# Three-layer graph network with relational messages, a gated cell and MLP

A Trainium2 kernel in raw Bass, and a series of changes to it. Each change is traced through the code, then its result is given.

The kernel sorts edges into 832 chunks of 128 slots, 52 groups of 16, each chunk belonging to one of 50 node tiles of 125 rows. In each of four passes gpsimd gathers source rows by the indices staged in `idx_st`, the tensor engine multiplies them by one-hot matrices into the four banks `ps`, and the vector engine adds each product into `acc` at the tile's offset. Two groups behind the gathers, a dense stage reads a finished tile of `acc` and runs it through transposes, matmuls and activations, with SP moving rows to and from DRAM. Counting semaphores such as `s_idx`, `s_rows`, `s_hot`, `s_sum`, `s_acc0` and `s_acc` order the engines, with thresholds computed from layer, group and chunk. If any tile's chunks end too late for the pipelined stage, a second loop under the flag `late` does every tile again.

## The inputs

The reference program's inputs, by name, type and shape:

~~~text
x: float32 [6250, 256]
src: int32 [100000]
dst: int32 [100000]
edge_type_2: int32 [100000]
L0_gnn_mask_embed: float32 [256]
L0_gnn_Wl: float32 [3, 256, 256]
L0_gnn_Wr: float32 [3, 256, 256]
L0_gnn_b: float32 [3, 256]
L0_gnn_gamma: float32 [3, 256]
L0_gnn_beta: float32 [3, 256]
L0_gnn_rmean: float32 [3, 256]
L0_gnn_rvar: float32 [3, 256]
L1_gnn_W_rel: float32 [2, 256, 256]
L1_gnn_b_rel: float32 [2, 256]
L1_gnn_W_ih: float32 [1024, 256]
L1_gnn_b_ih: float32 [1024]
L1_gnn_b_hh: float32 [1024]
L1_gnn_W1: float32 [128, 256]
L1_gnn_b1: float32 [128]
L1_gnn_W2: float32 [128, 128]
L1_gnn_b2: float32 [128]
L1_gnn_W3: float32 [256, 128]
L1_gnn_b3: float32 [256]
~~~

## The kernel

This version passes the check below. Parts that the changes do not touch are left out, as marked.

~~~python
from contextlib import ExitStack
import concourse.bass as bass
from concourse import mybir
F32 = mybir.dt.float32
I32 = mybir.dt.int32
ALU = mybir.AluOpType
ACT = mybir.ActivationFunctionType
N, E, D = 6250, 100000, 256
P = 128
KD = D // P
TN = 125
TILES = N // TN
EP, EC = 125, E // 125
GROUP = 16
HALF = GROUP // 2
CHUNKS = -(-(E // P + TILES) // GROUP) * GROUP
GROUPS = CHUNKS // GROUP
BLOCKS = -(-CHUNKS // P)
CP = BLOCKS * P
LEAD = GROUPS - TILES
W = D + 1
CROW = CP // 2
PS = 4
LAYERS = 3
EPS = 1e-5
SRC_BITS = 13
DST_SHIFT, REL_SHIFT = SRC_BITS, 2 * SRC_BITS
BIG = float(1 << 20)
XB = 5
assert TN * TILES == N and EP * EC == E and CHUNKS * P >= E + TILES * P and LEAD >= 1
HOOKS = {0: (3, 6), 2: (2, 4, 8, 10, 13), 3: (2, 4, 8, 10, 12)}
def gnn(nc, x, src, dst, rel, mask_embed, Wl, Wr, b, gamma, beta, rmean, rvar,
        WrelT, b_rel, WihT, b_ih, b_hh, W1T, b1, W2T, b2, W3T, b3, out):
    ctx = ExitStack()
    with ctx:
        ctx.enter_context(nc.allow_non_contiguous_dma(reason="bias columns and row ends: a few elements"))
        def sb(name, shape, dt=F32):
            return ctx.enter_context(nc.sbuf_tensor(name, shape, dt))
        def sem(name):
            return ctx.enter_context(nc.semaphore(name))
        rec_dram = nc.dram_tensor("rec_dram", (E + P,), I32, kind="Internal").ap()
        slot_dram = nc.dram_tensor("slot_dram", (CP * P,), I32, kind="Internal").ap()
        H = [nc.dram_tensor(f"h{i}_dram", (N, D), F32, kind="Internal").ap() for i in range(LAYERS)]
        X1 = nc.dram_tensor("x1_dram", (N, D), F32, kind="Internal").ap()
        MSG = nc.dram_tensor("msg_dram", (2 * N, D), F32, kind="Internal").ap()
# ... lines 46 to 117 left out
        slot0 = sb("slot0", [EP, TILES])
        belong = acc[0:TILES, 0:CP]
        first = acc[0:TILES, CP:2 * CP]
        u_rel = acc[:, 2 * CP:3 * CP].bitcast(I32)
        u_f = acc[:, 3 * CP:6 * CP].rearrange("p (k c) -> p k c", k=3)
        e_scan = u_f[0:EP, 0, 0:EC]
        pos_f = u_f[0:EP, 1, 0:EC]
# ... lines 125 to 148 left out
        N_WTS = len(weights)
        N_CONST = 16
        def bank(name):
            return ctx.enter_context(nc.psum_tensor(name, [P, 512], F32))
        ps = [bank(f"ps{i}") for i in range(PS)]
        pA, pB, pC, pD = bank("pA"), bank("pB"), bank("pC"), bank("pD")
        s_const = sem("s_const")
# ... lines 156 to 169 left out
        s_pos = sem("s_pos")
        s_run = sem("s_run")
        s_chunks = sem("s_chunks")
        s_scan = sem("s_scan")
        s_scan_pe = sem("s_scan_pe")
        s_unp = sem("s_unp")
        s_turn = sem("s_turn")
        s_x = [sem("s_x0"), sem("s_x1")]
        s_lnstat = sem("s_lnstat")
        s_lnsq = sem("s_lnsq")
        s_lnr = sem("s_lnr")
        s_lnh = sem("s_lnh")
        s_h0 = [sem("s_h00"), sem("s_h01")]
        s_mask = sem("s_mask")
        s_bn = sem("s_bn")
        s_bnsq = sem("s_bnsq")
        s_table = sem("s_table")
        s_held_v = sem("s_held_v")
        s_held_s = sem("s_held_s")
        s_held_g = sem("s_held_g")
        s_idx = sem("s_idx")
        s_rows = [sem(f"s_rows{u}") for u in range(GROUP)]
        s_hot = sem("s_hot")
        s_sum = sem("s_sum")
        s_acc0 = sem("s_acc0")
        s_acc = sem("s_acc")
        def dense_sems(n):
            names = ("loaded", "xloaded", "deg", "res", "scaled", "tr", "trc", "z", "new", "stored", "stored2",
                     "var", "sd", "rstd", "norm", "trh", "trhc", "y1", "y1c", "y2", "y2c",
                     "gates", "gatec", "cell", "cellt", "hid", "w1", "w1c", "w2", "w2c")
            return {k: sem(f"s_{n}_{k}") for k in names}
        S_IN = dense_sems("in")
        S_LATE = dense_sems("late")
        block = ctx.enter_context(nc.Block())
        BASE = {L: L * TILES for L in range(LAYERS + 1)}
        def sp_dense(sp, L, t, S):
            rw = bass.ds(t * TN, TN)
            n = BASE[L]
            if L < LAYERS:
                sp.dma_start(ht[0:TN, :], H[L][rw, :]).then_inc(S["loaded"], 16)
            else:
                sp.dma_start(xt[0:TN, :], X1[rw, :]).then_inc(S["loaded"], 16)
            if L == LAYERS - 1:
                sp.dma_start(xt[0:TN, :], x[rw, :]).then_inc(S["xloaded"], 16)
            if L < LAYERS - 1:
                sp.wait_ge(S["new"], t + (n + 1))
                sp.dma_start(H[L + 1][rw, :], hn[0:TN, :]).then_inc(S["stored"], 16)
                sp.wait_ge(S["stored"], t * 16 + 16 * (n + 1))
            elif L == LAYERS - 1:
                sp.wait_ge(S["new"], t + (n + 1))
                sp.dma_start(X1[rw, :], x1t[0:TN, :]).then_inc(S["stored"], 16)
                sp.wait_ge(S["y2c"], t + 1)
                sp.wait_ge(S["stored"], t * 16 + 16 * (n + 1))
                sp.dma_start(MSG.rearrange("(r n) d -> n r d", r=2)[rw, :, :], msg[0:TN, :, :])\
                    .then_inc(S["stored2"], 16)
                sp.wait_ge(S["stored2"], t * 16 + 16)
            else:
                sp.wait_ge(S["new"], t + (n + 1))
                sp.dma_start(out[rw, :], hn[0:TN, :]).then_inc(S["stored"], 16)
                sp.wait_ge(S["stored"], t * 16 + 16 * (n + 1))
        def dve_scale(v, L, t, S):
            n = BASE[L]
            a = acc[0:TN, bass.ds(t * W, D)]
            if L < LAYERS:
                v.tensor_scalar(deg[0:TN, 0:1], acc[0:TN, bass.ds(t * W + D, 1)], 1.0, None, ALU.max)\
                    .then_inc(S["deg"], 1)
                v.wait_ge(S["deg"], t * 2 + (2 * n + 1))
                v.reciprocal(deg[0:TN, 1:2], deg[0:TN, 0:1]).then_inc(S["deg"], 1)
                v.wait_ge(S["deg"], t * 2 + (2 * n + 2))
                v.tensor_scalar(aggn[0:TN, :], a, deg[0:TN, 1:2], None, ALU.mult)\
                    .then_inc(S["scaled"], 1)
            else:
                v.tensor_copy(aggn[0:TN, :], a).then_inc(S["scaled"], 1)
        def dve_new(v, L, t, S):
            n = BASE[L]
            v.wait_ge(S["z"], t + (n + 1))
            v.wait_ge(S["loaded"], t * 16 + 16 * (n + 1))
            if L < LAYERS - 1:
                v.scalar_tensor_tensor(hn[0:TN, :], pB[0:TN, 0:D], 0.0, ht[0:TN, :], ALU.max, ALU.add)\
                    .then_inc(S["new"], 1)
            elif L == LAYERS - 1:
                v.tensor_tensor(x1t[0:TN, :], pB[0:TN, 0:D], ht[0:TN, :], ALU.add)\
                    .then_inc(S["res"], 1)
                v.wait_ge(S["res"], t + 1)
                v.wait_ge(S["xloaded"], t * 16 + 16)
                v.tensor_tensor(x1t[0:TN, :], x1t[0:TN, :], xt[0:TN, :], ALU.add)\
                    .then_inc(S["new"], 1)
                v.wait_ge(S["new"], t + (n + 1))
                v.bn_stats(stat[0:TN, 0:6], x1t[0:TN, :]).then_inc(S["var"], 1)
                v.wait_ge(S["var"], t * 2 + 1)
                v.sem_inc(s_held_v, 1)
                v.bn_aggr(stat[0:TN, 6:8], stat[0:TN, 0:6]).then_inc(S["var"], 1)
            else:
                v.tensor_tensor(hn[0:TN, :], pB[0:TN, 0:D], xt[0:TN, :], ALU.add)\
                    .then_inc(S["new"], 1)
        def dve_norm(v, t, S):
            v.wait_ge(S["sd"], t + 1)
            v.reciprocal(stat[0:TN, 9:10], stat[0:TN, 8:9]).then_inc(S["rstd"], 1)
            v.wait_ge(S["rstd"], t + 1)
            v.tensor_scalar(hn[0:TN, :], x1t[0:TN, :], stat[0:TN, 6:7], stat[0:TN, 9:10],
                            ALU.subtract, ALU.mult).then_inc(S["norm"], 1)
        def dve_cell(v, t, S):
            v.wait_ge(S["gatec"], t + 1)
            v.tensor_tensor(cell[:, 0, :, :], gate[:, 0:2, :], gate[:, 2:4, :], ALU.mult)\
                .then_inc(S["cell"], 1)
            v.wait_ge(S["cellt"], t + 1)
            v.tensor_tensor(cell[:, 0, :, :], gate[:, 4:6, :], cell[:, 1, :, :], ALU.mult)\
                .then_inc(S["hid"], 1)
        def act_turned(a, L, t, S):
            a.wait_ge(S["tr"], t + (BASE[L] + 1))
            k = 4 if L < LAYERS else 2
            a.copy(tT[:, 0:k, :], pA[:, 0:k * TN].rearrange("p (k n) -> p k n", k=k)).then_inc(S["trc"], 1)
        def act_sd(a, t, S):
            a.wait_ge(S["var"], t * 2 + 2)
            a.activation(stat[0:TN, 8:9], stat[0:TN, 7:8], ACT.Sqrt, bias=eps_col[0:TN, :])\
                .then_inc(S["sd"], 1)
        def act_turned_h(a, t, S):
            a.wait_ge(S["trh"], t + 1)
            a.activation(tT[:, 0:2, :], pA[:, 0:2 * TN].rearrange("p (k n) -> p k n", k=2), ACT.Relu)\
                .then_inc(S["trhc"], 1)
        def act_y1(a, t, S):
            a.wait_ge(S["y1"], t + 1)
            for q in range(4):
                i = a.activation(y1[:, q, :], pC[:, q * TN:(q + 1) * TN], ACT.Relu,
                                 bias=brelc[:, q // 2, q % 2:q % 2 + 1])
            i.then_inc(S["y1c"], 1)
        def act_y2(a, t, S):
            a.wait_ge(S["y2"], t + 1)
            a.activation(msg[0:TN, :, :], pD[0:TN, :].rearrange("p (r d) -> p r d", r=2), ACT.Relu)\
                .then_inc(S["y2c"], 1)
        def act_gates(a, t, S):
            a.wait_ge(S["gates"], t + 1)
            for q, (c, f) in enumerate(((0, ACT.Sigmoid), (1, ACT.Sigmoid), (4, ACT.Tanh),
                                        (5, ACT.Tanh), (6, ACT.Sigmoid), (7, ACT.Sigmoid))):
                p = pB[:, q * TN:(q + 1) * TN] if q < 4 else pC[:, (q - 4) * TN:(q - 3) * TN]
                i = a.activation(gate[:, q, :], p, f, bias=bihc[:, 0, c:c + 1])
            i.then_inc(S["gatec"], 1)
            a.wait_ge(S["cell"], t + 1)
            a.activation(cell[:, 1, :, :], cell[:, 0, :, :], ACT.Tanh).then_inc(S["cellt"], 1)
        def act_mlp(a, t, S, k):
            a.wait_ge(S[f"w{k}"], t + 1)
            a.activation(z12[:, k - 1, :], pD[:, (k - 1) * P:(k - 1) * P + TN], ACT.Relu,
                         bias=b12[:, k - 1:k]).then_inc(S[f"w{k}c"], 1)
# ... lines 313 to 322 left out
        def pe_z(pe, L, t, S):
            pe.wait_ge(S["trc"], t + (BASE[L] + 1))
            for k in range(4):
                w = (wl if k < 2 else wr)[:, L, k % 2, :]
                pe.matmul(pB[0:TN, 0:D], tT[:, k, :], w, start=(k == 0), stop=False)
            pe.matmul(pB[0:TN, 0:D], ones[0:1, 0:TN], bnrow[0:1, 0, L * D:(L + 1) * D],
                      start=False, stop=True).then_inc(S["z"], 1)
        def pe_turn_h(pe, t, S):
            pe.wait_ge(S["norm"], t + 1)
            for k in range(2):
                i = pe.transpose(pA[:, k * TN:(k + 1) * TN], hn[0:TN, k * P:(k + 1) * P], ident[0:TN, 0:TN])
            i.then_inc(S["trh"], 1)
        def pe_y1(pe, t, S):
            pe.wait_ge(S["trhc"], t + 1)
            for q in range(4):
                r, m = q // 2, q % 2
                for k in range(2):
                    i = pe.matmul(pC[:, q * TN:(q + 1) * TN], wrel[:, r, k, m * P:(m + 1) * P],
                                  tT[:, k, :], start=(k == 0), stop=(k == 1))
            i.then_inc(S["y1"], 1)
        def pe_y2(pe, t, S):
            pe.wait_ge(S["y1c"], t + 1)
            for r in range(2):
                o = pD[0:TN, r * D:(r + 1) * D]
                for k in range(2):
                    pe.matmul(o, y1[:, 2 * r + k, :], wrel[:, r, k, :], start=(k == 0), stop=False)
                i = pe.matmul(o, ones[0:1, 0:TN], brelr[0:1, r, :], start=False, stop=True)
            i.then_inc(S["y2"], 1)
        def pe_gates(pe, t, S):
            pe.wait_ge(S["trc"], t + (BASE[LAYERS] + 1))
            for q, c in enumerate((0, 1, 4, 5, 6, 7)):
                o = pB[:, q * TN:(q + 1) * TN] if q < 4 else pC[:, (q - 4) * TN:(q - 3) * TN]
                for k in range(2):
                    i = pe.matmul(o, wih[:, k, c * P:(c + 1) * P], tT[:, k, :],
                                  start=(k == 0), stop=(k == 1))
            i.then_inc(S["gates"], 1)
        def pe_w1(pe, t, S):
            pe.wait_ge(S["hid"], t + 1)
            for k in range(2):
                i = pe.matmul(pD[:, 0:TN], w1[:, k, :], cell[:, 0, k, :], start=(k == 0), stop=(k == 1))
            i.then_inc(S["w1"], 1)
        def pe_w2(pe, t, S):
            pe.wait_ge(S["w1c"], t + 1)
            pe.matmul(pD[:, P:P + TN], w2[:, :], z12[:, 0, :], start=True, stop=True).then_inc(S["w2"], 1)
        def pe_w3(pe, t, S):
            pe.wait_ge(S["w2c"], t + 1)
            pe.matmul(pB[0:TN, 0:D], z12[:, 1, :], w3[:, :], start=True, stop=False)
            pe.matmul(pB[0:TN, 0:D], ones[0:1, 0:TN], b3r[0:1, :], start=False, stop=True)\
                .then_inc(S["z"], 1)
        def pe_stages(pe, L, t, S):
            if L < LAYERS - 1:
                return [lambda: pe_turn(pe, L, t, S), lambda: pe_z(pe, L, t, S)]
            if L == LAYERS - 1:
                return [lambda: pe_turn(pe, L, t, S), lambda: pe_z(pe, L, t, S),
                        lambda: pe_turn_h(pe, t, S), lambda: pe_y1(pe, t, S), lambda: pe_y2(pe, t, S)]
            return [lambda: pe_turn(pe, L, t, S), lambda: pe_gates(pe, t, S),
                    lambda: pe_w1(pe, t, S), lambda: pe_w2(pe, t, S), lambda: pe_w3(pe, t, S)]
        def hooks(L):
            return HOOKS[0 if L < LAYERS - 1 else L]
        @block.sync
        def _(sp):
            sp.dma_start(e_dst[:, :], dst.rearrange("(p c) -> p c", c=EC)).then_inc(s_edges, 16)
            sp.dma_start(e_next[0:EP - 1, :], dst.rearrange("(p c) -> p c", c=EC)[1:EP, 0:1])\
                .then_inc(s_edges, 16)
            sp.dma_start(e_src[:, :], src.rearrange("(p c) -> p c", c=EC)).then_inc(s_edges, 16)
            sp.dma_start(e_rel[:, :], rel.rearrange("(p c) -> p c", c=EC)).then_inc(s_edges, 16)
            xv = x.rearrange("(q t p) d -> q p t d", p=TN, t=XB)
            hv = H[0].rearrange("(q t p) d -> q p t d", p=TN, t=XB)
            for q in range(TILES // XB):
                if q >= 2:
                    sp.wait_ge(s_h0[q % 2], 16 * (q // 2))
                sp.dma_start(xs[:, q % 2, :, :], xv[q, :, :, :]).then_inc(s_x[q % 2], 16)
                if q >= 1:
                    sp.wait_ge(s_lnh, q)
                    sp.dma_start(hv[q - 1, :, :, :], xs[:, (q - 1) % 2, :, :])\
                        .then_inc(s_h0[(q - 1) % 2], 16)
            q = TILES // XB
            sp.wait_ge(s_lnh, q)
            sp.dma_start(hv[q - 1, :, :, :], xs[:, (q - 1) % 2, :, :]).then_inc(s_h0[(q - 1) % 2], 16)
            for k in range(2):
                sp.wait_ge(s_h0[k], 16 * (q // 2))
            sp.dma_start(H[0][0:1, :], mask_embed.rearrange("(a d) -> a d", a=1)).then_inc(s_mask, 16)
            sp.wait_ge(s_mask, 16)
            sp.wait_ge(s_rec, 1)
            sp.dma_start(rec_dram[0:E].rearrange("(p c) -> p c", c=EC), e_rec[:, :]).then_inc(s_rec_out, 16)
            sp.dma_start(rec_dram[E:E + P].rearrange("(a d) -> a d", a=1), zero_i[0:1, :])\
                .then_inc(s_rec_out, 16)
            sp.wait_ge(s_rec_out, 32)
            sp.wait_ge(s_flags, 1)
            unsorted = sp.value_load(flags[0:1, 0:1], min_val=0, max_val=1)
            late = sp.value_load(flags[0:1, 1:2], min_val=0, max_val=1)
            with sp.If(unsorted > 0):
                sv = slot_dram.rearrange("(j p c) -> j p c", p=P, c=P)
                for j in range(BLOCKS):
                    sp.dma_start(sv[j, :, :], zero_i[:, :]).then_inc(s_fill, 16)
                sp.wait_ge(s_fill, 16 * BLOCKS)
                sp.wait_ge(s_scat_all, 1)
                sp.dma_start(blk[:, :, :], slot_dram.rearrange("(j p c) -> p j c", p=P, c=P))\
                    .then_inc(s_blk, 16)
                sp.wait_ge(s_blk, 16)
            for L in range(LAYERS + 1):
                with sp.Fori(0, TILES) as t:
                    sp_dense(sp, L, t, S_IN)
                    sp.sem_inc(s_held_s, 1)
                with sp.If(late > 0):
                    with sp.Fori(0, TILES) as t:
                        sp_dense(sp, L, t, S_LATE)
                        sp.sem_inc(s_held_s, 1)
        @block.gpsimd
        def _(g):
            g.memset(ones[:, :], 1.0).then_inc(s_const, 1)
            g.memset(ident[:, :], 0.0).then_inc(s_const, 1)
            g.memset(eps_col[:, :], EPS).then_inc(s_const, 1)
            g.memset(zero_i[:, :], 0).then_inc(s_const, 1)
            g.memset(tile_p[:, 3:4], 0.0).then_inc(s_const, 1)
            g.wait_ge(s_const, 5)
            g.affine_select(out=ident[:, :], in_=ident[:, :], compare_op=ALU.not_equal, fill=1.0, base=0,
                            pattern=[[-1, P]], channel_multiplier=1).then_inc(s_const, 1)
            g.affine_select(out=tri[:, :], in_=ones[:, :], compare_op=ALU.is_gt, fill=0.0, base=0,
                            pattern=[[1, P]], channel_multiplier=-1).then_inc(s_const, 1)
            g.affine_select(out=tile_p[:, 3:4], in_=tile_p[:, 3:4], compare_op=ALU.not_equal, fill=BIG,
                            base=-(TILES - 1), pattern=[[0, 1]], channel_multiplier=1).then_inc(s_const, 1)
            def iota(ap, pattern, base, cm):
                g.iota(ap, pattern=pattern, base=base, channel_multiplier=cm,
                       allow_small_or_imprecise_dtypes=True).then_inc(s_const, 1)
            iota(bound[:, :], [[TN, TILES + 1]], 0, 0)
            iota(node_iota[:, :], [[1, TN]], 0, 0)
            iota(slot_iota[:, :], [[1, P]], 0, 0)
            iota(chunk_iota[:, :], [[1, CP]], 0, 0)
            iota(chunk_start[:, :], [[P * P, BLOCKS]], 0, P)
            iota(tile_p[:, 0:1], [[0, 1]], 0, TN)
            iota(tile_p[:, 1:2], [[0, 1]], 0, W)
            iota(tile_p[:, 2:3], [[0, 1]], GROUP * LEAD, GROUP)
            g.memset(rows[:, :, :], 1.0).then_inc(s_sum, GROUP)
            g.wait_ge(s_flags, 1)
            unsorted = g.value_load(flags[0:1, 0:1], min_val=0, max_val=1)
            late = g.value_load(flags[0:1, 1:2], min_val=0, max_val=1)
            with g.If(unsorted > 0):
                g.wait_ge(s_fill, 16 * BLOCKS)
                with g.Fori(0, EC // 8) as c:
                    g.wait_ge(s_stage, c * 2 + 2)
                    g.sem_inc(s_held_g, 1)
                    for k in range(8):
                        g.indirect_dma_start(
                            slot_dram.rearrange("(n a) -> n a", a=1),
                            bass.IndirectOffsetOnAxis(st_pos[:, k:k + 1], 0),
                            st_rec[:, k:k + 1], None).then_inc(s_scat, 16)
                    g.wait_ge(s_scat, c * 128 + 128)
                    g.nop().then_inc(s_posr, 1)
                g.nop().then_inc(s_scat_all, 1)
            with g.If(unsorted == 0):
                g.wait_ge(s_rec_out, 32)
                for j in range(BLOCKS):
                    g.indirect_dma_start(blk[:, j, :], None, rec_dram.rearrange("(n a) -> n a", a=1),
                                         bass.IndirectOffsetOnAxis(run_start[:, j:j + 1], 0))\
                        .then_inc(s_run, 16)
                g.wait_ge(s_run, 16 * BLOCKS)
                g.nop().then_inc(s_blk, 16)
            g.wait_ge(s_mask, 16)
            for L in range(LAYERS + 1):
                if L > 0:
                    g.wait_ge(S_IN["stored"], 16 * BASE[L])
                    if L == LAYERS:
                        g.wait_ge(S_IN["stored2"], 16 * TILES)
                    with g.If(late > 0):
                        g.wait_ge(S_LATE["stored"], 16 * BASE[L])
                        if L == LAYERS:
                            g.wait_ge(S_LATE["stored2"], 16 * TILES)
                table = H[L] if L < LAYERS else MSG
                with g.Fori(0, GROUPS) as i:
                    for u in range(GROUP):
                        if u % HALF == 0:
                            g.wait_ge(s_idx, i * 2 + (L * (2 * GROUPS + 1) + u // HALF + 1))
                            g.sem_inc(s_held_g, 1)
                        g.indirect_dma_start(rows[:, u, 0:D], None, table,
                                             bass.IndirectOffsetOnAxis(idx_st[:, u:u + 1], 0))\
                            .then_inc(s_rows[u], 16)
        @block.scalar
        def _(a):
            for to, frm in weights:
                a.dma_start(to, frm).then_inc(s_wts, 16)
            a.wait_ge(s_edges, 64)
# ... lines 505 to 517 left out
            a.wait_ge(s_flags, 1)
            unsorted = a.value_load(flags[0:1, 0:1], min_val=0, max_val=1)
            late = a.value_load(flags[0:1, 1:2], min_val=0, max_val=1)
            with a.If(unsorted > 0):
                a.wait_ge(s_pos, 1)
                with a.Fori(0, EC // 8) as c:
                    a.wait_ge(s_posr, c + 1)
                    a.copy(st_pos[:, :], pos_i[:, bass.ds(c * 8, 8)]).then_inc(s_stage, 1)
                    a.copy(st_rec[:, :], e_rec[:, bass.ds(c * 8, 8)]).then_inc(s_stage, 1)
            a.wait_ge(s_table, 1)
            for L in range(LAYERS + 1):
                idx = idx0 if L < LAYERS else idx1
                def stage(i, h, L=L, idx=idx):
                    a.wait_ge(s_sum, i * GROUP + (L * CHUNKS + (h + 1) * HALF))
                    a.copy(idx_st[:, h * HALF:(h + 1) * HALF],
                           idx[:, bass.ds(i * GROUP + h * HALF, HALF)]).then_inc(s_idx, 1)
                def early(t, S):
                    act_turned(a, L, t, S)
                    if L == LAYERS - 1:
                        act_sd(a, t, S)
                    if L == LAYERS:
                        act_gates(a, t, S)
                def late_part(t, S):
                    if L == LAYERS - 1:
                        act_turned_h(a, t, S)
                        act_y1(a, t, S)
                        act_y2(a, t, S)
                    if L == LAYERS:
                        act_mlp(a, t, S, 1)
                        act_mlp(a, t, S, 2)
                a.wait_ge(s_sum, L * CHUNKS + GROUP)
                if L > 0:
                    a.wait_ge(s_idx, L * (2 * GROUPS + 1))
                stage(0, 0)
                for i in range(LEAD):
                    stage(i, 1)
                    stage(i + 1, 0)
                with a.Fori(0, TILES) as t:
                    stage(t + LEAD, 1)
                    early(t, S_IN)
                    stage(t + (LEAD + 1), 0)
                    late_part(t, S_IN)
                with a.If(late > 0):
                    with a.Fori(0, TILES) as t:
                        early(t, S_LATE)
                        late_part(t, S_LATE)
        @block.vector
        def _(v):
            dv = 0
            def step(i):
                nonlocal dv
                i.then_inc(s_dv, 1)
                dv += 1
            def own():
                v.wait_ge(s_dv, dv)
            v.wait_ge(s_const, N_CONST)
            step(v.memset(cntb[:, 0:1], 0.0))
            step(v.memset(cntb[:, TILES:TILES + 1], float(EC)))
            step(v.memset(acc[:, :], 0.0))
            v.wait_ge(s_float, 1)
            step(v.scalar_tensor_tensor(e_tmp[:, 0:EC - 1], e_f[:, 0:EC - 1], 1.0, e_f[:, 1:EC],
                                        ALU.mult, ALU.is_gt, accum_out=bad[:, 0:1]))
            own()
            step(v.tensor_copy(bad[:, 2:3], e_f[:, EC - 1:EC]))
# ... lines 582 to 586 left out
            with v.Fori(0, (TILES - 1) // 7) as c:
                for k in range(7):
                    v.tensor_scalar(e_tmp[:, :], e_f[:, :], bound[0:EP, bass.ds(c * 7 + (k + 1), 1)], 0.0,
                                    ALU.is_lt, ALU.add, accum_out=cntb[:, bass.ds(c * 7 + (k + 1), 1)])\
                        .then_inc(s_dv, 1)
                    v.wait_ge(s_dv, c * 7 + (dv + k + 1))
            dv += TILES - 1
            v.nop().then_inc(s_float, 1)
            step(v.tensor_scalar(e_rec[:, :], e_dst[:, :], DST_SHIFT, None, ALU.logical_shift_left))
            step(v.tensor_scalar(e_rel[:, :], e_rel[:, :], REL_SHIFT, None, ALU.logical_shift_left))
# ... lines 597 to 604 left out
            own()
            step(v.tensor_scalar(tli[:, 0:1], tl[:, 2:3], float(P - 1), None, ALU.add))
            own()
            step(v.tensor_scalar(tli[:, 0:1], tli[:, 0:1], 7, None, ALU.arith_shift_right))
# ... lines 609 to 612 left out
            own()
            step(v.tensor_tensor(tl[:, 5:6], tl[:, 4:5], tl[:, 3:4], ALU.add))
            step(v.scalar_tensor_tensor(vals[:, 1:2], tl[:, 4:5], -float(P), tl[:, 0:1], ALU.mult, ALU.add))
            step(v.tensor_copy(vals[:, 0:1], tile_p[:, 0:1]))
            step(v.tensor_copy(vals[:, 2:3], tl[:, 1:2]))
            step(v.tensor_scalar(first[:, :], chunk_iota[:, :], tl[:, 4:5], None, ALU.is_equal))
            own()
            step(v.tensor_tensor(tl[:, 6:7], tl[:, 5:6], tile_p[:, 2:3], ALU.is_gt))
            step(v.tensor_tensor(tl[:, 7:8], tl[:, 5:6], tile_p[:, 3:4], ALU.add))
            own()
            step(v.tensor_scalar(belong[:, :], chunk_iota[:, :], tl[:, 7:8], None, ALU.is_lt))
            own()
            v.scalar_tensor_tensor(belong[:, :], chunk_iota[:, :], tl[:, 4:5], belong[:, :],
                                   ALU.is_ge, ALU.mult).then_inc(s_chunks, 1)
            v.wait_ge(s_pe, 3)
            step(v.tensor_copy(info[:, :, :], pA[:, 0:3 * BLOCKS].rearrange("p (j c) -> p j c", c=3)))
            step(v.tensor_scalar(flags[0:1, 1:2], pA[0:1, 32:33], 0.0, None, ALU.is_gt))
            step(v.tensor_copy(flagf[0:1, 0:2], pA[0:1, 34:36]))
            own()
            step(v.tensor_tensor(flagf[0:1, 2:3], flagf[0:1, 0:1], flagf[0:1, 1:2], ALU.add))
            step(v.tensor_tensor(info[:, :, 1], info[:, :, 1], chunk_start[:, :], ALU.add))
            own()
            v.tensor_scalar(flags[0:1, 0:1], flagf[0:1, 2:3], 0.0, None, ALU.is_gt).then_inc(s_dv, 1)
# ... lines 636 to 638 left out
            own()
            v.nop().then_inc(s_flags, 1)
            for h in range(2):
                step(v.tensor_copy(toff[0:1, h * CROW:(h + 1) * CROW], (pB, pC)[h][0:1, 0:CROW]))
# ... lines 643 to 649 left out
            own()
            step(v.tensor_tensor(bnrow[0:1, 0, :], bnrow[0:1, 0, :], bn[0:1, 1, :], ALU.mult))
            own()
            step(v.tensor_tensor(bnrow[0:1, 0, :], bnrow[0:1, 0, :], bnrow[0:1, 2, :], ALU.add))
            for w in (wl, wr):
                for k in range(KD):
                    step(v.tensor_tensor(w[:, :, k, :], w[:, :, k, :],
                                         bn[:, 1, :].rearrange("p (l d) -> p l d", d=D), ALU.mult))
            step(v.tensor_tensor(bihc[:, 0, :], bihc[:, 0, :], bihc[:, 1, :], ALU.add))
            for q in range(TILES // XB):
                v.wait_ge(s_x[q % 2], 16 * (q // 2 + 1))
# ... lines 661 to 669 left out
                v.scalar_tensor_tensor(lnm[:, q % 2, :, 0:1], lnm[:, q % 2, :, 0:1], -1.0,
                                       lnm[:, q % 2, :, 2:3], ALU.mult, ALU.mult).then_inc(s_lnr, 1)
            v.wait_ge(s_dv, dv)
            unsorted = v.value_load(flags[0:1, 0:1], min_val=0, max_val=1)
            late = v.value_load(flags[0:1, 1:2], min_val=0, max_val=1)
            v.wait_ge(s_lnh, TILES // XB)
            with v.If(unsorted > 0):
                v.memset(pos_f[:, :], 0.0).then_inc(s_scan, 1)
                v.tensor_tensor(ncnt[:, :], cntb[:, 1:TILES + 1], cntb[:, 0:TILES], ALU.subtract)\
                    .then_inc(s_scan, 1)
                v.tensor_scalar(diag[:, :], ident[0:TILES, 0:TILES], tl[:, 4:5], float(P), ALU.mult, ALU.mult)\
                    .then_inc(s_scan, 1)
                v.wait_ge(s_scan_pe, 1)
                v.tensor_scalar(slot0[:, :], pA[0:EP, 0:TILES], -1.0, None, ALU.add).then_inc(s_scan, 1)
                v.wait_ge(s_scan, 4)
                with v.Fori(0, TILES) as t:
                    v.tensor_scalar(e_tmp[:, :], e_f[:, :], bound[0:EP, bass.ds(t, 1)], None, ALU.is_ge)\
                        .then_inc(s_scan, 1)
                    v.wait_ge(s_scan, t * 5 + 5)
                    v.scalar_tensor_tensor(e_tmp[:, :], e_f[:, :], bound[0:EP, bass.ds(t + 1, 1)],
                                           e_tmp[:, :], ALU.is_lt, ALU.mult).then_inc(s_scan, 1)
                    v.wait_ge(s_scan, t * 5 + 6)
                    v.tensor_tensor_scan(e_scan[:, :], ones[0:EP, 0:1].to_broadcast([EP, EC]), e_tmp[:, :],
                                         slot0[:, bass.ds(t, 1)], ALU.mult, ALU.add).then_inc(s_scan, 1)
                    v.wait_ge(s_scan, t * 5 + 7)
                    v.tensor_tensor(e_scan[:, :], e_scan[:, :], e_tmp[:, :], ALU.mult).then_inc(s_scan, 1)
                    v.wait_ge(s_scan, t * 5 + 8)
                    v.tensor_tensor(pos_f[:, :], pos_f[:, :], e_scan[:, :], ALU.add).then_inc(s_scan, 1)
                    v.wait_ge(s_scan, t * 5 + 9)
                v.tensor_copy(pos_i[:, :], pos_f[:, :]).then_inc(s_pos, 1)
                v.nop().then_inc(s_posr, 1)
            v.wait_ge(s_blk, 16)
            bf = blk[:, :, :].rearrange("p j c -> p (j c)")
# ... lines 703 to 707 left out
            for j in range(BLOCKS):
                step(v.tensor_scalar(u_f[:, 2, j * P:(j + 1) * P], slot_iota[:, :], info[:, j, 2:3], BIG,
                                     ALU.is_ge, ALU.mult))
            step(v.scalar_tensor_tensor(u_f[:, 1, :], u_rel[:, :], float(N), u_src[:, :], ALU.mult, ALU.add))
            step(v.tensor_copy(u_f[:, 0, :], u_src[:, :]))
            own()
            for j in range(BLOCKS):
                c = slice(j * P, (j + 1) * P)
                step(v.scalar_tensor_tensor(u_f[:, 2, c], u_dst[:, c], info[:, j, 0:1], u_f[:, 2, c],
                                            ALU.subtract, ALU.add))
            own()
            v.nop().then_inc(s_unp, 1)
            n = 0
            for k, to in enumerate((idx0, idx1, dloc)):
                for h in range(2):
                    c = slice(512 * h, min(512 * (h + 1), CP))
                    v.wait_ge(s_turn, n + 1)
                    i = v.tensor_copy(to[:, c], (ps + [pA, pB])[n][:, 0:c.stop - c.start])
                    n += 1
                    i.then_inc(s_dv, 1)
                    dv += 1
            v.wait_ge(s_dv, dv)
            v.nop().then_inc(s_table, 1)
            v.nop().then_inc(s_acc0, PS)
            v.nop().then_inc(s_acc, PS)
            for L in range(LAYERS + 1):
                def chunk_head(i, L=L):
                    _, offs = nc.values_load_multi_w_load_instructions(
                        toff[0:1, bass.ds(i * GROUP, GROUP)], engines=(mybir.EngineType.DVE,),
                        min_val=0, max_val=(TILES - 1) * W,
                        skip_runtime_bounds_check_because="the table is made of offsets of tiles")
                    for h in range(2):
                        v.wait_ge(s_sum, i * GROUP + (L * CHUNKS + (h + 1) * HALF))
                        v.tensor_tensor(
                            onehot[:, h * HALF:(h + 1) * HALF, :],
                            node_iota[:, :].unsqueeze(1).to_broadcast([P, HALF, TN]),
                            dloc[:, bass.ds(i * GROUP + h * HALF, HALF)].unsqueeze(2)
                            .to_broadcast([P, HALF, TN]), ALU.is_equal).then_inc(s_hot, 1)
                    return offs
                def add(i, u, offs, L=L):
                    v.wait_ge(s_sum, i * GROUP + (L * CHUNKS + GROUP + u + 1))
                    for s_part, c0, c1 in ((s_acc0, 0, P), (s_acc, P, W)):
                        v.wait_ge(s_part, i * GROUP + (L * CHUNKS + PS + u))
                        a = acc[0:TN, bass.ds(offs[u] + c0, c1 - c0)]
                        v.scalar_tensor_tensor(a, a, keep[0:TN, bass.ds(i * GROUP + u, 1)],
                                               ps[u % PS][0:TN, c0:c1], ALU.mult, ALU.add)\
                            .then_inc(s_part, 1)
                def stages(t, S, L=L):
                    out_ = [lambda: dve_new(v, L, t, S)]
                    if L == LAYERS - 1:
                        out_.append(lambda: dve_norm(v, t, S))
                    if L == LAYERS:
                        out_.insert(0, lambda: dve_cell(v, t, S))
                    return out_
                at = {0: (8,), 2: (6, 7), 3: (7, 14)}[0 if L < LAYERS - 1 else L]
                with v.Fori(0, LEAD) as i:
                    offs = chunk_head(i)
                    for u in range(GROUP):
                        add(i, u, offs)
                with v.Fori(0, TILES) as t:
                    i = t + LEAD
                    v.wait_ge(s_acc0, i * GROUP + (L * CHUNKS + PS))
                    v.wait_ge(s_acc, i * GROUP + (L * CHUNKS + PS))
                    dve_scale(v, L, t, S_IN)
                    offs = chunk_head(i)
                    todo = stages(t, S_IN)
                    for u in range(GROUP):
                        add(i, u, offs)
                        if u in at:
                            todo[at.index(u)]()
                with v.If(late > 0):
                    v.wait_ge(s_acc0, (L + 1) * CHUNKS + PS)
                    v.wait_ge(s_acc, (L + 1) * CHUNKS + PS)
                    with v.Fori(0, TILES) as t:
                        dve_scale(v, L, t, S_LATE)
                        for s in stages(t, S_LATE):
                            s()
        @block.tensor
        def _(pe):
            pe.wait_ge(s_float, 2)
            pe.matmul(pA[0:TILES, 0:1], cntb[:, 0:TILES], ones[0:EP, 0:1], start=True, stop=True)
            pe.matmul(pA[0:TILES, 1:2], cntb[:, 1:TILES + 1], ones[0:EP, 0:1], start=True, stop=True)\
                .then_inc(s_pe, 1)
            pe.wait_ge(s_chunks, 1)
            pe.matmul(pA[0:TILES, 4:5], tri[0:TILES, 0:TILES], tl[:, 3:4], start=True, stop=True)\
                .then_inc(s_pe, 1)
            pe.wait_ge(s_chunks, 2)
            for j in range(BLOCKS):
                pe.matmul(pA[:, 3 * j:3 * j + 3], belong[:, j * P:(j + 1) * P], vals[:, :],
                          start=True, stop=True)
            pe.matmul(pA[:, 32:33], ones[0:TILES, :], tl[:, 6:7], start=True, stop=True)
            pe.matmul(pA[:, 34:36], ones[0:EP, :], bad[:, 0:2], start=True, stop=True)
            for h in range(2):
                c = slice(h * CROW, (h + 1) * CROW)
                pe.matmul((pB, pC)[h][0:1, 0:CROW], tile_p[:, 1:2], belong[:, c], start=True, stop=True)
                i = pe.matmul(ps[h][:, 0:CROW], ones[0:TILES, :], first[:, c], start=True, stop=True)
            i.then_inc(s_pe, 1)
            pe.wait_ge(s_flags, 1)
            unsorted = pe.value_load(flags[0:1, 0:1], min_val=0, max_val=1)
            late = pe.value_load(flags[0:1, 1:2], min_val=0, max_val=1)
            with pe.If(unsorted > 0):
                pe.wait_ge(s_scan, 3)
                pe.matmul(pA[0:EP, 0:TILES], tri[0:EP, 0:EP], ncnt[:, :], start=True, stop=False)
                pe.matmul(pA[0:EP, 0:TILES], ones[0:TILES, 0:EP], diag[:, :], start=False, stop=True)\
                    .then_inc(s_scan_pe, 1)
            pe.wait_ge(s_wts, 16 * N_WTS)
            pe.wait_ge(s_unp, 1)
            n = 0
            for k in range(3):
                for h in range(2):
                    c0, c1 = 512 * h, min(512 * (h + 1), CP)
                    for c in range(c0, c1, P):
                        i = pe.transpose((ps + [pA, pB])[n][:, c - c0:c - c0 + P], u_f[:, k, c:c + P],
                                         ident[:, :])
                    i.then_inc(s_turn, 1)
                    n += 1
            pe.wait_ge(s_table, 1)
            for L in range(LAYERS + 1):
                def product(i, u, L=L):
                    if u % HALF == 0:
                        pe.wait_ge(s_hot, i * 2 + (L * 2 * GROUPS + u // HALF + 1))
                    pe.wait_ge(s_rows[u], i * 16 + 16 * (L * GROUPS + 1))
                    pe.wait_ge(s_acc, i * GROUP + (L * CHUNKS + u + 1))
                    pe.matmul(ps[u % PS][0:TN, 0:W], onehot[:, u, :], rows[:, u, :], start=True, stop=True)\
                        .then_inc(s_sum, 1)
                with pe.Fori(0, LEAD) as i:
                    for u in range(GROUP):
                        product(i, u)
                with pe.Fori(0, TILES) as t:
                    todo = pe_stages(pe, L, t, S_IN)
                    for u in range(GROUP):
                        product(t + LEAD, u)
                        if u in hooks(L):
                            todo[hooks(L).index(u)]()
                with pe.If(late > 0):
                    with pe.Fori(0, TILES) as t:
                        for s in pe_stages(pe, L, t, S_LATE):
                            s()
_NAMES = ["x", "src", "dst", "edge_type_2", "L0_gnn_mask_embed", "L0_gnn_Wl", "L0_gnn_Wr", "L0_gnn_b",
# ... lines 847 to 849 left out
_TURNED = ("L1_gnn_W_rel", "L1_gnn_W_ih", "L1_gnn_W1", "L1_gnn_W2", "L1_gnn_W3")
def kernel(**inputs):
    import numpy as _np
    import concourse.bacc as _bacc
    from concourse import mybir as _mybir
    from concourse.bass_utils import run_bass_kernel_spmd as _run
    nc = _bacc.Bacc("TRN2", target_bir_lowering=False, num_devices=1)
    arrays, args = {}, []
    for name in _NAMES:
# ... lines 859 to 863 left out
        args.append(nc.dram_tensor(f"in_{name}_dram", a.shape, _mybir.dt.from_np(a.dtype),
                                   kind="ExternalInput").ap())
    args.append(nc.dram_tensor("out_0_dram", (N, D), _mybir.dt.float32, kind="ExternalOutput").ap())
# ... lines 867 to 870 left out
~~~

## The check

Each version is built for the chip and then run in the instruction-level simulator with its race detector on. The run must end, and the outputs must be finite and agree with the reference within bounds. A version can fail by a data race (a PSUM bank conflict among them), a semaphore race, a deadlock, NaN or inf, wrong values, a read of memory that it has not written, or a refusal by the build. The simulator fills memory that was never written with NaN and refuses most reads of bytes that still belong to an earlier tile.

## Change 1, to the kernel above

~~~diff
--- before.py
+++ after.py
@@ -728,7 +728,6 @@
                     dv += 1
             v.wait_ge(s_dv, dv)
             v.nop().then_inc(s_table, 1)
-            v.nop().then_inc(s_acc0, PS)
             v.nop().then_inc(s_acc, PS)
             for L in range(LAYERS + 1):
                 def chunk_head(i, L=L):
~~~

The change removes the `nop` that raises `s_acc0` by `PS` before the layer loop and keeps the one for `s_acc`. Two things are to be checked: whether every `s_acc0` threshold in `add` can be reached by increments issued before that wait, and whether the `s_acc` increments that `product` waits for still arrive in every group.

In `add` the loop over `((s_acc0, 0, P), (s_acc, P, W))` first runs `v.wait_ge(s_part, i * GROUP + (L * CHUNKS + PS + u))` on `s_acc0`. At `L = 0`, `i = 0`, `u = 0` the threshold is `PS`, that is 4. The increments come from `.then_inc(s_part, 1)` on the updates, and the earliest of these stands behind this wait on the same engine. Without the `nop` the count is 0, so the vector engine stops in its first `add`.

`s_acc` starts at 4 from the kept `nop`, and its first update follows the `s_acc0` one, so it is never issued. `product` asks for `u + 1` in group 0: chunks 0 to 3 pass, and chunk 4 needs 5. The tensor engine stops with `s_sum` at 16 + 4 = 20.

The scalar engine's `stage(1, 0)` needs 24, so `s_idx` rests at 2, and gpsimd needs 3 for group 1. SP waits in `sp_dense` for `S["new"]`, which `dve_new` raises behind the blocked vector engine. Every engine waits on one that is stopped, and the kernel deadlocks.

Verdict: it deadlocks.

Result: the version deadlocked.

~~~text
DeadlockException: Deadlock detected!
simulate(): machine quiescent with 12 timeline(s) still parked — deadlock:
  Core 0: DVE waits for an instruction of its own.
  The program has branches, so an instruction said to be still to come may never run.
  Core 0: DVE is stuck at I-6710 (FusedRegOps, just before kernel.py:751): s_acc0 (Sem156) is 0 and must be >= 4. DVE I-1744 (TensorScalarPtr, kernel.py:751) would add 1, but comes 1 instruction after this wait, on the same engine; 127 more instructions would add to it.
  Core 0: SP is stuck at I-151 (DMACopy, kernel.py:216): s_in_new (Sem166) is 0 and must be >= 1. DVE I-2396 (TensorScalarPtr, kernel.py:248) would add 1, but comes 171 instructions after I-6710, where DVE is stuck; 3 more instructions would add to it.
[cut]
~~~

## Change 2, to the kernel above

~~~diff
--- before.py
+++ after.py
@@ -185,13 +185,11 @@
         s_bnsq = sem("s_bnsq")
         s_table = sem("s_table")
         s_held_v = sem("s_held_v")
-        s_held_s = sem("s_held_s")
         s_held_g = sem("s_held_g")
         s_idx = sem("s_idx")
         s_rows = [sem(f"s_rows{u}") for u in range(GROUP)]
         s_hot = sem("s_hot")
         s_sum = sem("s_sum")
-        s_acc0 = sem("s_acc0")
         s_acc = sem("s_acc")
         def dense_sems(n):
             names = ("loaded", "xloaded", "deg", "res", "scaled", "tr", "trc", "z", "new", "stored", "stored2",
@@ -423,11 +421,9 @@
             for L in range(LAYERS + 1):
                 with sp.Fori(0, TILES) as t:
                     sp_dense(sp, L, t, S_IN)
-                    sp.sem_inc(s_held_s, 1)
                 with sp.If(late > 0):
                     with sp.Fori(0, TILES) as t:
                         sp_dense(sp, L, t, S_LATE)
-                        sp.sem_inc(s_held_s, 1)
         @block.gpsimd
         def _(g):
             g.memset(ones[:, :], 1.0).then_inc(s_const, 1)
@@ -461,7 +457,6 @@
                 g.wait_ge(s_fill, 16 * BLOCKS)
                 with g.Fori(0, EC // 8) as c:
                     g.wait_ge(s_stage, c * 2 + 2)
-                    g.sem_inc(s_held_g, 1)
                     for k in range(8):
                         g.indirect_dma_start(
                             slot_dram.rearrange("(n a) -> n a", a=1),
@@ -546,8 +541,6 @@
                         act_mlp(a, t, S, 1)
                         act_mlp(a, t, S, 2)
                 a.wait_ge(s_sum, L * CHUNKS + GROUP)
-                if L > 0:
-                    a.wait_ge(s_idx, L * (2 * GROUPS + 1))
                 stage(0, 0)
                 for i in range(LEAD):
                     stage(i, 1)
@@ -728,14 +721,11 @@
                     dv += 1
             v.wait_ge(s_dv, dv)
             v.nop().then_inc(s_table, 1)
-            v.nop().then_inc(s_acc0, PS)
             v.nop().then_inc(s_acc, PS)
             for L in range(LAYERS + 1):
                 def chunk_head(i, L=L):
-                    _, offs = nc.values_load_multi_w_load_instructions(
-                        toff[0:1, bass.ds(i * GROUP, GROUP)], engines=(mybir.EngineType.DVE,),
-                        min_val=0, max_val=(TILES - 1) * W,
-                        skip_runtime_bounds_check_because="the table is made of offsets of tiles")
+                    offs = [v.value_load(toff[0:1, bass.ds(i * GROUP + u, 1)], min_val=0,
+                                         max_val=(TILES - 1) * W) for u in range(GROUP)]
                     for h in range(2):
                         v.wait_ge(s_sum, i * GROUP + (L * CHUNKS + (h + 1) * HALF))
                         v.tensor_tensor(
@@ -746,12 +736,10 @@
                     return offs
                 def add(i, u, offs, L=L):
                     v.wait_ge(s_sum, i * GROUP + (L * CHUNKS + GROUP + u + 1))
-                    for s_part, c0, c1 in ((s_acc0, 0, P), (s_acc, P, W)):
-                        v.wait_ge(s_part, i * GROUP + (L * CHUNKS + PS + u))
-                        a = acc[0:TN, bass.ds(offs[u] + c0, c1 - c0)]
-                        v.scalar_tensor_tensor(a, a, keep[0:TN, bass.ds(i * GROUP + u, 1)],
-                                               ps[u % PS][0:TN, c0:c1], ALU.mult, ALU.add)\
-                            .then_inc(s_part, 1)
+                    v.wait_ge(s_acc, i * GROUP + (L * CHUNKS + PS + u))
+                    a = acc[0:TN, bass.ds(offs[u], W)]
+                    v.scalar_tensor_tensor(a, a, keep[0:TN, bass.ds(i * GROUP + u, 1)],
+                                           ps[u % PS][0:TN, 0:W], ALU.mult, ALU.add).then_inc(s_acc, 1)
                 def stages(t, S, L=L):
                     out_ = [lambda: dve_new(v, L, t, S)]
                     if L == LAYERS - 1:
@@ -766,7 +754,6 @@
                         add(i, u, offs)
                 with v.Fori(0, TILES) as t:
                     i = t + LEAD
-                    v.wait_ge(s_acc0, i * GROUP + (L * CHUNKS + PS))
                     v.wait_ge(s_acc, i * GROUP + (L * CHUNKS + PS))
                     dve_scale(v, L, t, S_IN)
                     offs = chunk_head(i)
@@ -776,7 +763,6 @@
                         if u in at:
                             todo[at.index(u)]()
                 with v.If(late > 0):
-                    v.wait_ge(s_acc0, (L + 1) * CHUNKS + PS)
                     v.wait_ge(s_acc, (L + 1) * CHUNKS + PS)
                     with v.Fori(0, TILES) as t:
                         dve_scale(v, L, t, S_LATE)
~~~

The change merges the two `acc` updates under `s_acc`, loads tile offsets by `value_load`, and drops `s_acc0`, `s_held_s`, one `s_held_g` increment and the scalar engine's layer-start `s_idx` wait. Two things are to be checked: whether consecutive layers' writes of `idx_st[:, 0:HALF]` stay ordered without that wait, and whether `s_acc` alone orders every `acc` update and `ps` reuse.

Each layer calls `stage` 1 + 2 · 2 + 2 · 50 = 105 times, and each call adds 1 to `s_idx`. The last call, `stage(t + (LEAD + 1), 0)` at `t = 49`, writes `idx_st[:, 0:HALF]` for group 52, one past the groups that are gathered. The gather waits of layer 0 end at count 104, so no gather of that layer, and no product behind one, depends on the 105th write.

At `L = 1` the next write of these columns is `stage(0, 0)`. Ahead of it stands `a.wait_ge(s_sum, L * CHUNKS + GROUP)`, 848, which is 16 plus the 832 products of layer 0. Those rest on the first 104 calls only. The Trainium skill's page "PSUM — Partial Sum Buffer" calls ScalarE's queue strict FIFO, which is an order of issue. Nothing shows the 105th write complete, so the two writes race.

`s_acc` starts at 4 and rises once per `add`. Update n waits for 4 + n, and product n waits for n + 1, so update n − 4 has finished with the bank. That place holds, but the race on `idx_st` stands.

Verdict: it fails with a data race.

Result: the version failed with a data race.

~~~text
RaceCondition: Single-core race (core 0)
WRITE(idx_st) without proper synchronization with prior op WRITE(idx_st) which is Activation instruction #236, but this WRITE is only synchronized with Activation instructions through #235.
Prior Instruction I-947 : ACT TensorCopy out=[dt.int32@idx_st_set:[[16, 128], [1, 8]]] in=[dt.int32@idx0_set:R[Activation_tmp_950][[896, 128], [1, 8]]]  update:S[s_idx]++1
Current Instruction I-971 : ACT TensorCopy wait:S[s_sum]>=840 out=[dt.int32@idx_st_set:[[16, 128], [1, 8]]] in=[dt.int32@idx0_set:[[896, 128], [1, 8]]]  update:S[s_idx]++1
~~~

## Change 3, to the kernel above

~~~diff
--- before.py
+++ after.py
@@ -191,7 +191,6 @@
         s_rows = [sem(f"s_rows{u}") for u in range(GROUP)]
         s_hot = sem("s_hot")
         s_sum = sem("s_sum")
-        s_acc0 = sem("s_acc0")
         s_acc = sem("s_acc")
         def dense_sems(n):
             names = ("loaded", "xloaded", "deg", "res", "scaled", "tr", "trc", "z", "new", "stored", "stored2",
@@ -728,7 +727,6 @@
                     dv += 1
             v.wait_ge(s_dv, dv)
             v.nop().then_inc(s_table, 1)
-            v.nop().then_inc(s_acc0, PS)
             v.nop().then_inc(s_acc, PS)
             for L in range(LAYERS + 1):
                 def chunk_head(i, L=L):
@@ -746,12 +744,10 @@
                     return offs
                 def add(i, u, offs, L=L):
                     v.wait_ge(s_sum, i * GROUP + (L * CHUNKS + GROUP + u + 1))
-                    for s_part, c0, c1 in ((s_acc0, 0, P), (s_acc, P, W)):
-                        v.wait_ge(s_part, i * GROUP + (L * CHUNKS + PS + u))
-                        a = acc[0:TN, bass.ds(offs[u] + c0, c1 - c0)]
-                        v.scalar_tensor_tensor(a, a, keep[0:TN, bass.ds(i * GROUP + u, 1)],
-                                               ps[u % PS][0:TN, c0:c1], ALU.mult, ALU.add)\
-                            .then_inc(s_part, 1)
+                    v.wait_ge(s_acc, i * GROUP + (L * CHUNKS + PS + u))
+                    a = acc[0:TN, bass.ds(offs[u], W)]
+                    v.scalar_tensor_tensor(a, a, keep[0:TN, bass.ds(i * GROUP + u, 1)],
+                                           ps[u % PS][0:TN, 0:W], ALU.mult, ALU.add).then_inc(s_acc, 1)
                 def stages(t, S, L=L):
                     out_ = [lambda: dve_new(v, L, t, S)]
                     if L == LAYERS - 1:
@@ -766,7 +762,6 @@
                         add(i, u, offs)
                 with v.Fori(0, TILES) as t:
                     i = t + LEAD
-                    v.wait_ge(s_acc0, i * GROUP + (L * CHUNKS + PS))
                     v.wait_ge(s_acc, i * GROUP + (L * CHUNKS + PS))
                     dve_scale(v, L, t, S_IN)
                     offs = chunk_head(i)
@@ -776,7 +771,6 @@
                         if u in at:
                             todo[at.index(u)]()
                 with v.If(late > 0):
-                    v.wait_ge(s_acc0, (L + 1) * CHUNKS + PS)
                     v.wait_ge(s_acc, (L + 1) * CHUNKS + PS)
                     with v.Fori(0, TILES) as t:
                         dve_scale(v, L, t, S_LATE)
~~~

The change replaces the two column-wise updates in `add` by one over all `W` columns, counted on `s_acc`, and removes `s_acc0` with its waits. Two things are to be checked: whether the `s_acc` counts order each `acc` update after the one before and ahead of `dve_scale`, and whether the `s_acc` wait in `product` covers the full read of the `ps` bank it overwrites.

Number the chunks n = `L * CHUNKS + i * GROUP + u`. `s_acc` starts at `PS` = 4, and each `add` now issues one update with `.then_inc(s_acc, 1)`. Update n waits for 4 + n, a count that is reached only when all n earlier updates have completed, so each read and write of `acc` follows the one before. Ahead of `dve_scale` the wait asks for `i * GROUP + (L * CHUNKS + PS)`. With `i = t + LEAD` this is 36 at the first trip, so all 32 updates of the two lead groups are complete over all 257 columns. The late loop asks for `(L + 1) * CHUNKS + PS`, which the layer's 832 updates reach.

`product` n writes `ps[u % PS]` after waiting for `s_acc` to reach n + 1, so updates up to n − 4 are complete. Update n − 4 is the previous reader of that bank, since 16 is a multiple of 4, and it reads `0:W` in one instruction. Its single increment covers the full read. In the other direction update n waits for `s_sum` at 16 + n + 1, which product n supplies.

Verdict: it passes the check.

Result: the version passed the check.

## Change 4, to the kernel above

~~~diff
--- before.py
+++ after.py
@@ -732,10 +732,8 @@
             v.nop().then_inc(s_acc, PS)
             for L in range(LAYERS + 1):
                 def chunk_head(i, L=L):
-                    _, offs = nc.values_load_multi_w_load_instructions(
-                        toff[0:1, bass.ds(i * GROUP, GROUP)], engines=(mybir.EngineType.DVE,),
-                        min_val=0, max_val=(TILES - 1) * W,
-                        skip_runtime_bounds_check_because="the table is made of offsets of tiles")
+                    offs = [v.value_load(toff[0:1, bass.ds(i * GROUP + u, 1)], min_val=0,
+                                         max_val=(TILES - 1) * W) for u in range(GROUP)]
                     for h in range(2):
                         v.wait_ge(s_sum, i * GROUP + (L * CHUNKS + (h + 1) * HALF))
                         v.tensor_tensor(
@@ -766,7 +764,6 @@
                         add(i, u, offs)
                 with v.Fori(0, TILES) as t:
                     i = t + LEAD
-                    v.wait_ge(s_acc0, i * GROUP + (L * CHUNKS + PS))
                     v.wait_ge(s_acc, i * GROUP + (L * CHUNKS + PS))
                     dve_scale(v, L, t, S_IN)
                     offs = chunk_head(i)
@@ -776,7 +773,6 @@
                         if u in at:
                             todo[at.index(u)]()
                 with v.If(late > 0):
-                    v.wait_ge(s_acc0, (L + 1) * CHUNKS + PS)
                     v.wait_ge(s_acc, (L + 1) * CHUNKS + PS)
                     with v.Fori(0, TILES) as t:
                         dve_scale(v, L, t, S_LATE)
~~~

The change loads the sixteen tile offsets by separate `value_load` calls and removes the `s_acc0` waits ahead of both `dve_scale` loops, leaving the split updates in `add`. Two things are to be checked: whether the `s_acc` wait also guarantees that columns `0:P` of `acc` are written before `dve_scale` reads them, and whether `offs[u]` holds the same offset of `toff` as before.

`add` issues two updates per chunk on the vector engine: columns `0:P`, counted on `s_acc0`, then `P:W`, counted on `s_acc`. At the first trip of the `TILES` loop the kept wait asks `s_acc` for 32 + 4 = 36, so all 32 second halves are complete. The last `add` before it waited for `s_acc0` at 4 + 31, so the first 31 halves `0:P` are complete too. The remaining one is followed on the same engine by its `P:W` update, and `dve_scale` waits for that. The Trainium skill's page "VectorE: DVE Perf Modes" states that one intervening vector instruction removes the stale read of an earlier vector write. Here that instruction exists and its completion is awaited. The late loop waits for `(L + 1) * CHUNKS + PS` behind the same order of halves.

`offs[u]` is now loaded from `toff[0:1, bass.ds(i * GROUP + u, 1)]`, which is element `u` of the former slice `bass.ds(i * GROUP, GROUP)`, with the same bounds 0 and 49 · 257. `chunk_head` loads all sixteen before the group's first `add`, so every update addresses the same columns.

Verdict: it passes the check.

Result: the version passed the check.
